# A change to a kernel

A Trainium2 kernel in raw Bass. Each change is traced through the code before it is run; then its result is given, and at the end why.

## The inputs

The reference program's inputs, by name, type and shape:

~~~text
x: float32 [64, 128, 256]
ctx_1024: float32 [64, 128, 256]
L0_xattn_igate_w: float32 [4, 768]
L0_xattn_igate_b: float32 [4]
L0_xattn_fgate_w: float32 [4, 768]
L0_xattn_fgate_b: float32 [4]
L0_xattn_out_w: float32 [256]
L0_ffn_weight: float32 [256, 256]
L1_xattn_Wq: float32 [256, 256]
L1_xattn_Wkv: float32 [256, 512]
L1_ffn_w_gate: float32 [1024, 256]
L1_ffn_w_up: float32 [1024, 256]
L1_ffn_w_down: float32 [256, 1024]
~~~

## The kernel

This version passes the check below. Parts that the changes do not touch are left out, as marked.

~~~python
from contextlib import ExitStack
import concourse.bass as bass
from concourse import mybir
P = 128
B = 64
E = 256
NH = 4
DH = E // NH
EC = E // P
GB = 4
NG = B // GB
INNER = 1024
IC = INNER // P
AUG = DH + 1
VG = E + 2 * NH + NH
BANKS = 8
LN_EPS = 1e-5
NORM_EPS = 1e-8
Q_EPS = 1e-5
ROUND = 12582912.0
OFFSET = 1536.0
CODE = 8388608.0 + 0x6600
ALU = mybir.AluOpType
ACT = mybir.ActivationFunctionType
AX = mybir.AxisListType
# ... lines 26 to 28 left out
STAGES = ("TB", "TC", "DX", "MB", "QK", "T1", "F0", "W0", "UA", "TX", "UB", "WG", "VG", "T2", "SC",
          "TA", "GA", "WU", "WT", "O", "WD")
NEW = {"TC", "TX", "VG", "GA", "TA"}
MID = {"TB", "DX", "MB", "QK", "UA", "UB"}
OLD = {"T1", "F0", "T2", "SC", "WT", "O"}
WEIGHTS = {"W0", "WG", "WU", "WD"}
USES = {"KQ": 2, "GT": 1, "TB": 1, "TC": 2, "TX": 2, "UA": 2, "UB": 2, "TA": 1, "GA": 1, "MB": 1, "WS": 1, "W0": 1, "WG": 2, "WU": 2,
        "WD": 2}
def uses(stages):
    return [(s, i) for s in stages for i in range(USES.get(s, GB))]
def stages(*groups):
    return [s for s in STAGES if any(s in g for g in groups)]
FIRST = uses(("TC", "TX", "VG", "KQ", "GT", "GA", "WS", "TA"))
SECOND, BODY, NEXT, LAST = (uses(stages(*g)) for g in ((NEW, MID, WEIGHTS), (NEW, MID, OLD), (MID, OLD), (OLD,)))
ROUNDS = len(BODY) // BANKS
assert len(BODY) % BANKS == 0
def half(b):
    return ("UA" if b < GB // 2 else "UB"), b % (GB // 2)
class Banks:
    def __init__(self, order, start, before):
        count = [sum(1 for i in range(start) if i % BANKS == k) for k in range(BANKS)]
        self.at = {}
        self.stages = list(dict.fromkeys(stage for stage, _ in order))
        for i, use in enumerate(order):
            k = (start + i) % BANKS
            count[k] += 1
            self.at[use] = (k, count[k] + before)
    def __call__(self, stage, i=0):
        return self.at[(stage, i)]
def build(nc, x, ctx_in, ig_w, ig_b, fg_w, fg_b, out_w, w0, wq, wkv, w_gate, w_up, w_down, out):
    rows_q = nc.dram_tensor("rows_q", [B, P, E], BF16, kind="Internal").ap()
    with ExitStack() as ctx:
        def sb(name, shape, dt=F32):
            return ctx.enter_context(nc.sbuf_tensor(name, shape, dt))
        def sem(name):
            return ctx.enter_context(nc.semaphore(name))
        banks = ctx.enter_context(nc.psum_tensor("bank", [P, BANKS, 512], F32))
# ... lines 66 to 69 left out
        before = sb("before", [P, P])
# ... lines 71 to 82 left out
        WX = sb("WX", [P, EC, VG])
        WGQ = sb("WGQ", [P, EC, 2 * NH])
        gate_bias = sb("gate_bias", [P, 2 * NH])
        GT = sb("GT", [P, EC, E])
        W0T = sb("W0T", [P, EC, E])
        WGU = sb("WGU", [P, EC, 2, INNER], BF16)
        WD = sb("WD", [P, IC, E], F16)
# ... lines 90 to 123 left out
        D = sb("D", [P, GB, NH, P])
        C = sb("C", [P, GB, NH, P])
# ... lines 126 to 150 left out
        def flat(t):
            names = " ".join("abc"[:len(t.shape) - 1])
            return t[tuple(slice(None) for _ in t.shape)].rearrange(f"p {names} -> p ({names})")
        def rows(t, n, dt=F32):
            return flat(t).bitcast(dt).rearrange("p (r n) -> p r n", n=n) if dt != F32 else \
                flat(t).rearrange("p (r n) -> p r n", n=n)
# ... lines 157 to 170 left out
        c_in = [sem(f"c_in{p}") for p in range(2)]
        x_out = sem("x_out")
        stats = [sem(f"stats{i}") for i in range(4)]
        aggr = [sem(f"aggr{i}") for i in range(4)]
        veps = [sem(f"veps{i}") for i in range(4)]
        rstd = [sem(f"rstd{i}") for i in range(4)]
        qn_ready = sem("qn_ready")
        shift_ready = [sem(f"shift_ready{i}") for i in range(4)]
        mean_rstd = [sem(f"mean_rstd{i}") for i in range(4)]
        nrm_ready = [sem(f"nrm_ready{i}") for i in range(2)]
# ... lines 181 to 206 left out
        FB = 4
        fx = [xg[:, 0, :, :], xg[:, 1, :, :], cg[:, 0, :, :], cg[:, 1, :, :]]
        fn = raw[:, 0:GB, :]
        fr = raw[:, GB:2 * GB, :]
        famax = sb("famax", [P, FB])
        fainv = sb("fainv", [P, FB])
        fscale = sb("fscale", [P, FB])
# ... lines 214 to 231 left out
        f_out = [sem(f"f_out{p}") for p in range(2)]
        f_n = sem("f_n")
        f_am = sem("f_am")
        f_sc = sem("f_sc")
        f_r = sem("f_r")
        f_q = sem("f_q")
        x_turned = [sem(f"x_turned{s}") for s in range(FB)]
        q_out = sem("q_out")
        f_back = sem("f_back")
        f_hm = sem("f_hm")
# ... lines 242 to 254 left out
        def hold(name, eng, semaphore, value):
            eng.wait_ge(semaphore, value)
            eng.sem_inc(held[name], 1)
# ... lines 258 to 261 left out
        def grp(t, g):
            return t[bass.ds(g * GB, GB), :, :].rearrange("b s e -> s b e")
        def schedule(eng, turn):
            turn(Banks(FIRST, 0, 0), 0, None, None, None, None, 0, 0)
            turn(Banks(SECOND, len(FIRST), 0), 1, 0, None, None, None, 1, 1)
            start = len(FIRST) + len(SECOND)
            for z in range(NG - 2):
                y, w = (z - k if z >= k else None for k in (1, 2))
                turn(Banks(BODY, start, z * ROUNDS), z + 2, z + 1, z, y, w, z % 2, (z + 2) % 3)
            turn(Banks(NEXT, start, (NG - 2) * ROUNDS), None, NG - 1, NG - 2, NG - 3, NG - 4, 0, NG % 3)
            turn(Banks(LAST, start + len(NEXT), (NG - 2) * ROUNDS), None, None, NG - 1, NG - 2, NG - 3, 1, (NG + 1) % 3)
        def feed_forward(eng, turn, behind={}):
            def static(g):
                turn(g, g % 4, g == 0, g == NG - 1)
                if g in behind:
                    behind[g]()
            for g in range(3):
                static(g)
            with eng.Fori(0, NG // 4 - 2) as j:
                for p in range(4):
                    turn(4 * j + p + 3, (p + 3) % 4, False, False)
            for g in range(NG - 5, NG):
                static(g)
        @block.sync
        def _(sp):
# ... lines 287 to 300 left out
            def store(g):
                sp.wait_ge(x3_ready, GB * g + GB)
                sp.dma_start(grp(out, g), x3[:, :, :]).then_inc(x_out, 16)
            def load(g, p):
                sp.wait_ge(vaug_ready, GB * (g - 1))
                sp.dma_start(cg[:, p, :, :], grp(ctx_in, g)).then_inc(c_in[p], 16)
            def load_x(g, p):
                sp.wait_ge(x1_ready, g - 1)
                sp.dma_start(xg[:, p, :, :], grp(x, g)).then_inc(x_in[p], 16)
            sp.dma_start(xg[:, 1, :, :], grp(x, 1)).then_inc(x_in[1], 16)
            sp.dma_start(cg[:, 1, :, :], grp(ctx_in, 1)).then_inc(c_in[1], 16)
            load(2, 0)
            load_x(2, 0)
            with sp.Fori(0, NG // 2 - 2) as j:
                for p in range(2):
                    z = 2 * j + p
                    load(z + 3, 1 - p)
                    load_x(z + 3, 1 - p)
                    store(z)
            load(NG - 1, 1)
            load_x(NG - 1, 1)
            store(NG - 4)
            store(NG - 3)
            store(NG - 2)
            sp.wait_ge(x1_ready, NG)
            sp.wait_ge(vaug_ready, GB * NG)
            sp.wait_ge(x_out, 16 * (NG - 1))
            sp.wait_ge(q_out, 16 * (NG - 2) + 16)
            def rows_turned(b, s):
                sp.dma_start_transpose(fqT[:, s, :, :], rows_q[b, :, :] if isinstance(b, int) else
                                       rows_q[bass.ds(b, 1), :, :].rearrange("o s e -> (o s) e")).then_inc(x_turned[s], 16)
            for b in range(FB):
                rows_turned(b, b)
            for g in range(4):
                sp.dma_start(fx[g], grp(out, g)).then_inc(f_in[g], 16)
            store(NG - 1)
            def written():
                sp.wait_ge(q_out, 16 * NG + 16)
                sp.wait_ge(x_out, 16 * NG)
            def turn(g, p, first, last):
                for s in range(FB):
                    i = FB * g + s
                    if not last:
                        hold("sp", sp, u_full, i + 1)
                        rows_turned(i + FB, s)
                    if s == FB - 1 and not first:
                        sp.wait_ge(f_done, FB * g)
                        sp.dma_start(grp(out, g - 1), fo[(p + 1) % 2][:, :, :]).then_inc(f_out[(p + 1) % 2], 16)
                        if not (isinstance(g, int) and g + 3 >= NG):
                            q = (p + 3) % 4
                            sp.dma_start(fx[q], grp(out, g + 3)).then_inc(f_in[q], 16)
            feed_forward(sp, turn, {NG - 5: written})
            sp.wait_ge(f_done, B)
            sp.dma_start(grp(out, NG - 1), fo[1][:, :, :]).then_inc(f_out[1], 16)
            for p in range(2):
                sp.wait_ge(f_out[p], 8 * NG + 16)
        @block.tensor
        def _(pe):
            pe.wait_ge(consts, 1)
            pe.wait_ge(wprep, 1)
            for c in range(EC):
                pe.transpose(ps[6][:, 8 * c:8 * c + 8], grow[:, c * P:(c + 1) * P], ident[0:8, 0:8])
                mm = pe.transpose(ps[6][:, 16 + 8 * c:24 + 8 * c], gsum[:, c * P:(c + 1) * P], ident[0:8, 0:8])
            mm.then_inc(wpe, 1)
            pe.matmul(ps[7][:, 0:8], ones[0:1, :], brow[:, :], start=True, stop=True)
            pe.matmul(ps[7][:, 128:128 + E], ones[0:1, :], orow[:, :], start=True, stop=True).then_inc(wpe, 1)
            def turn(bank, n, m, z, y, w, p, r):
                q = 1 - p
                def open_(stage, i=0):
                    k, value = bank(stage, i)
                    pe.wait_ge(clear[k], value)
                    return ps[k]
                def shut(mm, stage, i=0):
                    mm.then_inc(full[bank(stage, i)[0]], 1)
                def moved(stage, i=0):
                    k, value = bank(stage, i)
                    pe.wait_ge(clear[k], value + 1)
                for stage in bank.stages:
                    if stage == "QK":
                        for pair in range(GB // 2):
                            o = [open_("QK", 2 * pair + odd) for odd in range(2)]
                            for i in range(GB):
                                b, c = 2 * pair + i // 2, i % 2
                                mm = [pe.matmul(o[odd][:, i * P:(i + 1) * P],
                                                qcT[q][odd * DH:(odd + 1) * DH, EC + c, b, :],
                                                qcT[q][odd * DH:(odd + 1) * DH, c, b, :],
                                                start=True, stop=True) for odd in range(2)]
                            for odd in range(2):
                                shut(mm[odd], "QK", 2 * pair + odd)
                    if stage == "WS":
                        o = open_("WS")
                        pe.wait_ge(wprep, 5)
                        shut(pe.matmul(o[:, 0:4], ones[:, :], part_abs[:, :], start=True, stop=True), "WS")
                    if stage in WEIGHTS:
                        k = ("W0", "WG", "WU", "WD").index(stage)
# ... lines 396 to 408 left out
                    if stage == "DX":
                        pe.wait_ge(spl_ready, m + 1)
                        if isinstance(m, int) and m == 0:
                            pe.wait_ge(ready, 1)
                        o = [open_("DX", b) for b in range(GB)]
                        tile = [slice(32 * b, 32 * b + 32) for b in range(GB)]
                        for b in range(GB):
                            pe.matmul(o[b][:, :], spl[q][tile[b], :], pick[tile[b], :, :],
                                      start=True, stop=False, skip_group_check=True)
                        for h in range(NH):
                            mm = [pe.matmul(o[b][:, h * P:(h + 1) * P], unpick[tile[b], h, :], spl[q][tile[b], :],
                                            start=False, stop=True, skip_group_check=True) for b in range(GB)]
                        for b in range(GB):
                            shut(mm[b], "DX", b)
# ... lines 423 to 440 left out
                    if stage in ("TA", "TB"):
                        rows_at, turned = (0, qcT[p]) if stage == "TA" else (1, qcT[q])
                        o = open_(stage)
                        if isinstance(n, int) and n == 0:
                            moved("GT")
                        for c in range(EC):
# ... lines 447 to 468 left out
                    if stage == "VG":
                        if isinstance(n, int) and n == 0:
                            pe.wait_ge(wcopy, 2)
                            pe.wait_ge(wload[6], 16)
                        for b in range(GB):
# ... lines 474 to 476 left out
                            for c in range(EC):
                                pe.matmul(o[:, 0:VG], qcT[p][:, EC + c, b, :], WX[:, c, :],
                                          start=(c == 0), stop=False, skip_group_check=True)
                            for c in range(EC):
                                mm = pe.matmul(o[:, E:E + 2 * NH], qcT[p][:, c, b, :], WGQ[:, c, :],
                                               start=False, stop=(c == EC - 1), skip_group_check=True)
                            shut(mm, "VG", b)
                    if stage == "GA":
# ... lines 485 to 487 left out
                        ig = igr[:, :, :].rearrange("p b r -> p (b r)")
                        pe.matmul(o[:, 0:P], lf, before[:, :], start=True, stop=False)
                        pe.matmul(o[:, 0:P], ig, ident[:, :], start=False, stop=True)
                        shut(pe.matmul(o[:, P:2 * P], lf, upto[:, :], start=True, stop=True), "GA")
                    if stage == "MB":
                        o = open_("MB")
                        pe.wait_ge(m_ready, m + 1)
                        picked = ident[:, :].rearrange("p (b j) -> p b j", j=32)[:, :, NH:2 * NH]
                        shut(pe.matmul(o[:, 0:16], mT[:, :], picked, start=True, stop=True), "MB")
                    if stage in ("UA", "UB"):
                        for b in range(GB):
# ... lines 499 to 506 left out
                            for h in range(NH):
                                mm = pe.matmul(o[:, h * AUG:(h + 1) * AUG], C[:, b, h, :],
                                               vaug[q][:, b, h, :], start=True, stop=True)
                            shut(mm, *half(b))
                    if stage in ("T1", "T2"):
# ... lines 512 to 539 left out
                    if stage == "O":
                        for b in range(GB):
                            o = open_("O", b)
                            moved("WT", b)
                            shut(pe.matmul(o[:, 0:E], ewT[:, b, :], vg[(r + 1) % 3][:, b, 0:E],
                                           start=True, stop=True), "O", b)
            schedule(pe, turn)
            pe.wait_ge(phase1, 2)
            def gate_up(i, s, g):
                pe.wait_ge(x_turned[s], 16 * g + 16)
                for which, (k, clear_k, full_k) in enumerate(((bG, g_clear, g_full), (bU, u_clear, u_full))):
                    pe.wait_ge(clear_k, i + 1)
                    for half in range(2):
                        for c in range(EC):
                            mm = pe.matmul(ps[k + half], fqT[:, s, c, :],
                                           WGU[:, c, which, half * 512:(half + 1) * 512],
                                           start=(c == 0), stop=(c == EC - 1))
                    mm.then_inc(full_k, 1)
            def product_rows(i, s):
                pe.wait_ge(f_hr, i + 1)
                pe.wait_ge(h_clear, i + 1)
                for c in range(IC):
                    mm = pe.transpose(bank_h[s % 2][:, c * P:(c + 1) * P], fhr_low[:, s % 2, c * P:(c + 1) * P], ident_h[:, :])
                mm.then_inc(h_full, 1)
            def down(i, s):
                pe.wait_ge(o_clear, i + 1)
                o = ps[bO + s % 2]
                pe.wait_ge(h_clear, i + 3)
                for c in range(IC):
                    mm = pe.matmul(o[:, 0:E], fhT[:, s % 2, c * P:(c + 1) * P], WD[:, c, :],
                                   start=(c == 0), stop=(c == IC - 1))
                mm.then_inc(o_full, 1)
            def ffn_turn(g, p, first, last):
                for s in range(FB):
                    i = FB * g + s
                    gate_up(i, s, g)
                    if s > 1 or not first:
                        product_rows(i - 2, s + 2)
                    if s > 2 or not first:
                        down(i - 3, s + 1)
            feed_forward(pe, ffn_turn)
            product_rows(B - 2, 2)
            down(B - 3, 1)
            product_rows(B - 1, 3)
            down(B - 2, 2)
            down(B - 1, 3)
        @block.scalar
        def _(act):
            act.preload_act_table_set("natural_log_exp_and_others")
            act.wait_ge(wpe, 1)
            for c in range(EC):
                act.activation(WGQ[:, c, :], ps[6][:, 8 * c:8 * c + 8], ACT.Copy, scale=8.0)
                a = act.activation(WX[:, c, E:E + 8], ps[6][:, 16 + 8 * c:24 + 8 * c], ACT.Copy)
            a.then_inc(wcopy, 1)
            act.wait_ge(wpe, 2)
            act.activation(gate_bias[:, :], ps[7][:, 0:8], ACT.Copy)
            act.activation(head_scale[:, :], ps[7][:, 128:128 + E], ACT.Copy, bias=1.0).then_inc(wcopy, 1)
            def scale_rows(y, batches):
                if 0 in batches:
                    act.wait_ge(f_sc, 3 * y + 3)
                    if not isinstance(y, int) or y > 0:
                        act.wait_ge(f_q, y)
                for b in batches:
                    act.activation(fr[:, b, :], fn[:, b, :], ACT.Identity, scale=fs127[:, b:b + 1],
                                   bias=magic[:, 0:1]).then_inc(f_r, 1)
            def normalise_rows(y):
                act.wait_ge(shift_ready[3], y + 1)
                if not isinstance(y, int) or y > 0:
                    act.wait_ge(f_r, GB * y)
                for b in range(GB):
                    act.activation(fn[:, b, :], x3[:, b, :], ACT.Identity, scale=rs[3][:, b:b + 1],
                                   bias=shift[3][:, b:b + 1]).then_inc(f_n, 1)
            def whole_rows(g):
                act.wait_ge(f_r, GB * g + GB)
                act.wait_ge(q_out, 16 * g + 16)
                act.activation(fq[:, :, :], fr, ACT.Copy, bias=-CODE).then_inc(f_q, 1)
            def store_rows(g):
                act.wait_ge(f_q, g + 1)
                act.dma_start(grp(rows_q, g), fq[:, :, :]).then_inc(q_out, 16)
            def last_rows_normalised():
                whole_rows(NG - 2)
                normalise_rows(NG - 1)
                store_rows(NG - 2)
            def last_rows_stored():
                scale_rows(NG - 1, range(GB))
                whole_rows(NG - 1)
                store_rows(NG - 1)
            def turn(bank, n, m, z, y, w, p, r):
                q = 1 - p
                def filled(stage, i=0):
                    k, value = bank(stage, i)
                    act.wait_ge(full[k], value)
                    return ps[k], clear[k]
                def normalise(i, src, group, done):
                    act.wait_ge(shift_ready[i], group + 1)
                    for b in range(GB):
                        act.activation(nrm[:, b, :], src[:, b, :], ACT.Identity, scale=rs[i][:, b:b + 1],
                                       bias=shift[i][:, b:b + 1]).then_inc(done, 1)
                def turned_copies(stage, dst):
                    for b in range(GB):
                        o, done = filled(stage, b)
                        act.activation(dst[:, b, :], o[:, 0:E], ACT.Copy).then_inc(done, 1)
                def half_copies(stage, first):
                    for i in range(GB // 2):
                        o, done = filled(stage, i)
                        act.activation(qcT[p][:, first:first + EC, 2 * i:2 * i + 2, :],
                                       o[:, :].rearrange("p (c b s) -> p c b s", c=EC, b=2), ACT.Copy).then_inc(done, 1)
                def key_copy(stage, dst):
                    o, done = filled(stage)
                    act.activation(dst, o[:, :], ACT.Copy).then_inc(done, 1)
                def weight_copies(stage):
                    for i in range(USES[stage]):
                        o, done = filled(stage, i)
                        dst = (flat(W0T) if stage == "W0" else WGU[:, i, 0, :] if stage == "WG" else
                               WGU[:, i, 1, :] if stage == "WU" else flat(WD)[:, i * INNER:(i + 1) * INNER])
                        act.activation(dst, o.bitcast(F16)[:, 0:(2 * E if stage == "W0" else INNER)],
                                       ACT.Copy).then_inc(done, 1)
                def products_out(stage):
                    for b in range(GB):
                        if half(b)[0] != stage:
                            continue
                        o, done = filled(*half(b))
                        v = o[:, 0:NH * AUG].rearrange("p (h d) -> p h d", h=NH)
                        act.activation(us[:, b, :, :], v, ACT.Copy)
                        act.activation(usq[:, b, :, :], v[:, :, 0:DH], ACT.Square).then_inc(done, 1)
                def vg_copy(b):
                    o, done = filled("VG", b)
                    act.activation(vg[r][:, b, :], o[:, 0:VG], ACT.Copy).then_inc(done, 1)
                weights = isinstance(m, int) and m == 0
                starting = isinstance(n, int) and n == 0
                if z is not None:
                    normalise(1, x1, z, nrm_ready[0])
# ... lines 672 to 686 left out
                if n is not None:
                    act.wait_ge(shift_ready[0], n + 1)
                    for b in range(GB):
                        act.activation(qn[:, b, :], xg[:, p, b, :], ACT.Identity, scale=rs[0][:, b:b + 1],
                                       bias=shift[0][:, b:b + 1]).then_inc(qn_ready, 1)
                if w is not None:
                    whole_rows(w)
                if m is not None:
                    products_out("UA")
# ... lines 696 to 699 left out
                if w is not None:
                    store_rows(w)
                if weights:
                    weight_copies("WG")
                if y is not None:
                    normalise_rows(y)
                if n is not None:
                    vg_copy(0)
# ... lines 708 to 728 left out
                if y is not None:
                    scale_rows(y, (0, 1))
                if z is not None:
                    for b in range(GB):
# ... lines 733 to 749 left out
                    weight_copies("WD")
                if y is not None:
                    scale_rows(y, (2, 3))
            schedule(act, turn)
            act.sem_inc(phase1, 1)
            act.wait_ge(phase1, 2)
            def silu(i, s, g, p):
                if s == 0:
                    act.wait_ge(f_back, g + 1)
                act.wait_ge(g_full, i + 1)
                act.activation(fsil[:, s % 2, :], gate, ACT.Silu, scale=fback[:, p, s % FB, 0:1]).then_inc(g_clear, 1)
            def product_t(i, s):
                act.wait_ge(h_full, i + 1)
                act.activation(fhT[:, s % 2, :], bank_h[s % 2], ACT.Copy, bias=-OFFSET).then_inc(h_clear, 1)
            def scale_out(i, s):
                act.wait_ge(f_hback, i + 1)
                act.wait_ge(o_full, i + 1)
                if not isinstance(i, int) or i > 1:
                    act.wait_ge(f_done, i - 1)
                act.activation(fy[:, s % 2, :], ps[bO + s % 2][:, 0:E], ACT.Identity,
                               scale=hback[:, s % FB:s % FB + 1]).then_inc(o_clear, 1)
            def ffn_turn(g, p, first, last):
                for s in range(FB):
                    i = FB * g + s
                    silu(i, s, g, p % 2)
                    if s > 1 or not first:
                        product_t(i - 2, s + 2)
                    if s > 2 or not first:
                        scale_out(i - 3, s + 1)
            feed_forward(act, ffn_turn, {0: last_rows_normalised, 2: last_rows_stored})
            product_t(B - 2, 2)
            scale_out(B - 3, 1)
            product_t(B - 1, 3)
            scale_out(B - 2, 2)
            scale_out(B - 1, 3)
        @block.gpsimd
        def _(pool):
            pool.memset(ident[:, :], 0.0)
            pool.memset(ident_h[:, :], 0.0)
            pool.memset(upto[:, :], 1.0)
            pool.memset(before[:, :], 1.0)
            pool.memset(minus_half[:, :], -0.5)
            pool.memset(magic[:, :], CODE)
            pool.memset(zero[:, :], 0.0)
            pool.memset(ones[:, :], 1.0)
            pool.memset(nlf[:, :, :], 0.0)
            pool.memset(igr[:, :, :], 0.0)
            for p in range(2):
                pool.memset(vaug[p][:, :, :, DH:AUG], 1.0)
            for c in range(EC):
                last = pool.memset(WX[:, c, E + 2 * NH:VG], 0.0)
            last.then_inc(sel0, 1)
            pool.wait_ge(sel0, 1)
            for c in range(EC):
                for k in range(2):
                    last = pool.memset(WX[k * DH:(k + 1) * DH, c, E + 2 * NH + 2 * c + k:E + 2 * NH + 2 * c + k + 1],
                                       1.0 / DH)
            last.then_inc(sel0, 1)
            pool.wait_ge(sel0, 2)
# ... lines 809 to 815 left out
            def power(i, group):
                pool.wait_ge(veps[i], group + 1)
                pool.tensor_tensor(rs[i][:, :], ve[i][:, :], minus_half[:, 0:GB], ALU.pow).then_inc(rstd[i], 1)
            def shifts(i, group):
                pool.wait_ge(rstd[i], group + 1)
                pool.tensor_tensor(shift[i][:, :], mv[i][:, :, 0], rs[i][:, :], ALU.mult).then_inc(mean_rstd[i], 1)
                pool.wait_ge(mean_rstd[i], group + 1)
                pool.tensor_tensor(shift[i][:, :], zero[:, 0:GB], shift[i][:, :],
                                   ALU.subtract).then_inc(shift_ready[i], 1)
            def cut(bank, pair):
                for b in (2 * pair, 2 * pair + 1):
                    k, value = bank("DX", b)
                    hold("pool", pool, clear[k], value + 1)
                    pool.affine_select(out=D[:, b, :, :], in_=D[:, b, :, :], compare_op=ALU.is_ge, fill=0.0,
                                       base=0, pattern=[[0, NH], [1, P]], channel_multiplier=-1).then_inc(d_cut, 1)
            def turn(bank, n, m, z, y, w, p, r):
                def scale_heads(b):
                    k, value = bank(*half(b))
                    pool.wait_ge(clear[k], value + 1)
                    pool.tensor_tensor(hh[:, b, :].rearrange("p (h d) -> p h d", h=NH), us[:, b, :, 0:DH],
                                       head_scale[:, :].rearrange("p (h d) -> p h d", h=NH),
                                       ALU.mult).then_inc(h_scaled, 1)
                if m is not None:
                    cut(bank, 0)
                    cut(bank, 1)
                if n is not None:
                    power(0, n)
                    shifts(0, n)
                if y is not None:
                    power(3, y)
                    shifts(3, y)
                if m is not None:
                    scale_heads(0)
                    scale_heads(1)
                if z is not None:
                    power(2, z)
                    shifts(2, z)
                if m is not None:
                    scale_heads(2)
                    scale_heads(3)
                    pool.wait_ge(h_var, m + 1)
                    pool.tensor_tensor(hr[:, :], hv[:, :], minus_half[:, :], ALU.pow).then_inc(h_rstd, 1)
                if n is not None:
                    for b in range(GB):
                        k, value = bank("VG", b)
                        pool.wait_ge(clear[k], value + 1)
                        mean = vg[r][:, b, E + 2 * NH:VG].unsqueeze(2).broadcast_to([P, NH, DH])
                        pool.tensor_tensor(vaug[p][:, b, :, 0:DH], cg[:, p, b, :].rearrange("p (h d) -> p h d", h=NH),
                                           mean, ALU.subtract).then_inc(vaug_ready, 1)
                if m is not None:
                    power(1, m)
                    shifts(1, m)
                if m is None and z is not None:
                    power(3, z)
                    shifts(3, z)
            schedule(pool, turn)
            def scale_back(i, s):
                if not isinstance(i, int) or i > 3:
                    pool.wait_ge(o_clear, i - 1)
                hold("pool", pool, f_hstep, i + 1)
                pool.tensor_scalar(hback[:, s % FB:s % FB + 1], hstep7[:, s % FB:s % FB + 1], mean_abs[:, 3:4], 1.0,
                                   ALU.mult, ALU.mult).then_inc(f_hback, 1)
            def ffn_round(i, s):
                if not isinstance(i, int) or i > 1:
                    pool.wait_ge(h_full, i - 1)
                hold("pool", pool, f_hs, i + 1)
                pool.tensor_scalar(fhr[:, s % 2, :], fh[:, s % 2, :], hscale[:, s % FB:s % FB + 1], CODE,
                                   ALU.mult, ALU.add).then_inc(f_hr, 1)
            def ffn_out(i, s, g, p):
                if s == 0:
                    pool.wait_ge(f_out[p % 2], 8 * (g - p % 2) + 16)
                    pool.wait_ge(f_in[p], 4 * (g - p) + 16)
                pool.wait_ge(o_clear, i + 3)
                pool.tensor_tensor(fo[p % 2][:, s, :], fy[:, s % 2, :], fx[p][:, s, :], ALU.add).then_inc(f_done, 1)
            def ffn_turn(g, p, first, last):
                for s in range(FB):
                    i = FB * g + s
                    scale_back(i, s)
                    ffn_round(i, s)
                    if s > 2:
                        ffn_out(i - 3, s - 3, g, p)
                    elif not first:
                        ffn_out(i - 3, s + 1, g - 1, (p - 1) % 4)
            pool.wait_ge(phase1, 2)
            feed_forward(pool, ffn_turn)
            for s in range(1, FB):
                ffn_out(B - FB + s, s, NG - 1, 3)
        @block.vector
        def _(dve):
            for k in range(BANKS):
                dve.sem_inc(clear[k], 1)
            for freed, spare in ((g_clear, 1), (u_clear, 1), (h_clear, 2), (o_clear, 2)):
                dve.sem_inc(freed, spare)
            dve.sem_inc(q_out, 16)
            for p in range(2):
                dve.sem_inc(f_out[p], 16)
            chain = [0]
            def link(ins):
                chain[0] += 1
                ins.then_inc(hstep, 1)
                dve.wait_ge(hstep, chain[0])
            def statistics(i, src, group):
                for b in range(GB):
                    dve.bn_stats(st[i][:, b, :], src[:, b, :]).then_inc(stats[i], 1)
                hold("dve", dve, stats[i], GB * group + GB)
                for b in range(GB):
                    dve.bn_aggr(mv[i][:, b, :], st[i][:, b, :]).then_inc(aggr[i], 1)
                dve.wait_ge(aggr[i], GB * group + GB)
                dve.tensor_scalar(ve[i][:, :], mv[i][:, :, 1], LN_EPS, 64.0 if i == 0 else 1.0,
                                  ALU.add, ALU.mult).then_inc(veps[i], 1)
            def part_sum(n):
                dve.wait_ge(wload[2 + n], 16)
                dve.tensor_reduce(part_abs[:, n:n + 1], w_raw[n], AX.XY, ALU.add,
                                  apply_absolute_value=True).then_inc(wprep, 1)
            def means(bank):
                k, value = bank("WS")
                dve.wait_ge(full[k], value)
                dve.tensor_scalar(mean_abs[:, 0:1], ps[k][:, 0:1], 1.0 / (E * E), Q_EPS, ALU.mult, ALU.max)
                link(dve.tensor_scalar(mean_abs[:, 1:4], ps[k][:, 1:4], 1.0 / (INNER * E), Q_EPS, ALU.mult, ALU.max))
                link(dve.reciprocal(mean_inv[:, :], mean_abs[:, :]))
                dve.sem_inc(clear[k], 1)
            def ternary(n):
                link(dve.tensor_scalar(w_raw[n], w_raw[n], mean_inv[:, n:n + 1], ROUND, ALU.mult, ALU.add))
                link(dve.tensor_scalar(w_raw[n], w_raw[n], ROUND, 1.0, ALU.subtract, ALU.min))
                dve.tensor_scalar(w_tern[n], w_raw[n], -1.0, None, ALU.max).then_inc(tern, 1)
            def row_steps(y):
                dve.wait_ge(f_n, GB * y + GB)
                dve.tensor_reduce(famax[:, :], fn[:, :, :], AX.X, ALU.max,
                                  apply_absolute_value=True).then_inc(f_am, 1)
                dve.wait_ge(f_am, y + 1)
                dve.tensor_scalar(fscale[:, :], famax[:, :], Q_EPS, None, ALU.max).then_inc(f_sc, 1)
                dve.wait_ge(f_sc, 3 * y + 1)
                dve.reciprocal(fainv[:, :], fscale[:, :]).then_inc(f_sc, 1)
                for k in range(2):
                    dve.tensor_scalar(back[:, bass.ds(y * GB, GB), k], fscale[:, :], mean_abs[:, 1 + k:2 + k],
                                      1.0 / 127.0, ALU.mult, ALU.mult).then_inc(fsc1, 1)
                dve.wait_ge(f_sc, 3 * y + 2)
                dve.tensor_scalar(fs127[:, :], fainv[:, :], 127.0, None, ALU.mult).then_inc(f_sc, 1)
            dve.wait_ge(x_in[0], 16)
            statistics(0, xg[:, 0, :, :], 0)
            dve.wait_ge(wload[0], 80)
            dve.tensor_tensor(gsum[:, :], grow[:, E:2 * E], grow[:, 2 * E:3 * E], ALU.add).then_inc(wprep, 1)
            dve.wait_ge(consts, 1)
            link(dve.tensor_reduce(row_is[:, :], ident[:, :].rearrange("p (b j) -> p j b", j=32), AX.X, ALU.add))
            link(dve.tensor_reduce(row_of[:, :, :].rearrange("p t h -> p (t h)"),
                                   row_is[:, 0:24].rearrange("p (k r) -> p r k", r=2 * NH), AX.X, ALU.add))
            dve.tensor_reduce(below[:, 0:1], row_is[:, 8:24], AX.X, ALU.add, negate=True)
            dve.tensor_reduce(below[:, 1:2], row_is[:, 16:24], AX.X, ALU.add, negate=True)
            link(dve.tensor_reduce(kind[:, :], row_of[:, :, :], AX.X, ALU.add))
            link(dve.tensor_tensor(keep[:, :], kind[:, 1:2], kind[:, 0:1], ALU.subtract))
            dve.tensor_scalar(running[:, :], ones[:, :], keep[:, 0:1], 3.0e38, ALU.mult, ALU.mult)
            dve.tensor_copy(pick[:, :, :], row_of[:, 0, :].unsqueeze(2).broadcast_to([P, NH, P]))
            link(dve.tensor_scalar(unpick[:, :, :], row_of[:, 1, :].unsqueeze(2).broadcast_to([P, NH, P]), -1.0, None,
                                   ALU.mult))
            dve.sem_inc(ready, 1)
            for n in range(3):
                part_sum(n)
            def turn(bank, n, m, z, y, w, p, r):
                q = 1 - p
                def filled(stage, i=0):
                    k, value = bank(stage, i)
                    dve.wait_ge(full[k], value)
                    return ps[k], clear[k]
                def moved(stage, i):
                    k, value = bank(stage, i)
                    dve.wait_ge(clear[k], value + 1)
                def cut_product(pair):
                    dve.wait_ge(d_cut, GB * m + 2 * pair + 2)
                    for odd in range(2):
                        o, done = filled("QK", 2 * pair + odd)
                        view = [t[:, 2 * pair:2 * pair + 2, odd::2, :] for t in (C, D)]
                        dve.tensor_tensor(view[0], o[:, :].rearrange("p (b h s) -> p b h s", b=2, h=2),
                                          view[1], ALU.mult).then_inc(done, 1)
                weights = isinstance(m, int) and m == 0
                rep = [P, GB, 6, NH]
                if n is not None and not (isinstance(n, int) and n == 0):
                    dve.wait_ge(x_in[p], 8 * (n - p) + 16)
                    statistics(0, xg[:, p, :, :], n)
# ... lines 994 to 1009 left out
                if m is not None:
                    for b in range(GB):
                        moved(*half(b))
                        dve.tensor_reduce(hvar[:, 4 * b:4 * b + 4], usq[:, b, :, :], AX.X, ALU.add).then_inc(u_copied, 1)
                    sums = us[:, :, :, DH:AUG].rearrange("p b h o -> p (b h o)")
                    dve.scalar_tensor_tensor(out=hn[:, :], in0=sums, scalar=-1.0, in1=sums,
                                             op0=ALU.mult, op1=ALU.max).then_inc(hchain, 1)
                    dve.wait_ge(hchain, 5 * m + 1)
                    dve.tensor_tensor(he[:, :], hn[:, :], thr[q][:, :], ALU.max).then_inc(hchain, 1)
                    dve.wait_ge(hchain, 5 * m + 2)
                    dve.tensor_scalar(hn[:, :], he[:, :], NORM_EPS, 1e18, ALU.add, ALU.min).then_inc(hchain, 1)
# ... lines 1021 to 1028 left out
                if y is not None:
                    row_steps(y)
                if weights:
                    k, value = bank("WG", 1)
                    dve.wait_ge(full[k], value)
                    ternary(3)
                if n is not None:
# ... lines 1036 to 1041 left out
                    dve.wait_ge(gstep, 4 * n + 2)
                    dve.tensor_tensor(gabs[:, :, :], gates[:, :, NH:], gneg[:, :, :], ALU.max).then_inc(gstep, 1)
                    dve.tensor_copy(igr[:, :, 0:24].rearrange("p b (k h) -> p b k h", h=NH),
                                    gates[:, :, 0:NH].unsqueeze(2).broadcast_to(rep)).then_inc(g_ready, 1)
                    dve.tensor_scalar(gneg[:, :, :], gneg[:, :, :], 0.0, None, ALU.max).then_inc(gstep, 1)
                if isinstance(n, int) and n == 0:
                    part_sum(3)
                if n is not None:
# ... lines 1050 to 1054 left out
                if z is not None:
                    for b in range(GB):
                        k, value = bank("SC", b)
                        dve.wait_ge(full[k], value)
                        dve.tensor_reduce(negmax[:, b:b + 1], ps[k][:, 0:P], AX.X, ALU.max,
                                          negate=True).then_inc(maxed, 1)
                if m is not None:
                    dve.wait_ge(h_rstd, m + 1)
# ... lines 1063 to 1072 left out
                if n is not None:
                    moved("GA", 0)
                    dve.tensor_tensor_scan(out=am_run[:, :], data0=running[:, :], data1=am[:, :], initial=-3.0e38,
                                           op0=ALU.min, op1=ALU.max).then_inc(am_ready, 1)
                    dve.wait_ge(am_ready, n + 1)
                    dve.tensor_copy(hi_b[:, :], am_run[:, :]).then_inc(sstep, 1)
                    dve.wait_ge(sstep, 3 * n + 1)
                    dve.scalar_tensor_tensor(out=r1[:, :], in0=hi_b[:, :], scalar=below[:, 0:1],
                                             in1=am_run[:, :], op0=ALU.mult, op1=ALU.add).then_inc(sstep, 1)
                    dve.wait_ge(sstep, 3 * n + 2)
                    dve.tensor_copy(mid_b[:, :], r1[:, :]).then_inc(sstep, 1)
                    dve.wait_ge(sstep, 3 * n + 3)
                    dve.scalar_tensor_tensor(out=spl[p][:, :], in0=mid_b[:, :], scalar=below[:, 1:2],
                                             in1=r1[:, :], op0=ALU.mult, op1=ALU.add).then_inc(spl_ready, 1)
                    dve.tensor_tensor(mT[:, :], ncs[:, :], am_run[:, :], ALU.subtract).then_inc(m_ready, 1)
                if z is not None:
                    moved("SC", GB - 1)
                    dve.reciprocal(einv[:, :], esum[:, :]).then_inc(inved, 1)
                    dve.wait_ge(inved, z + 1)
                    if not isinstance(z, int) or z > 0:
                        dve.wait_ge(x_out, 16 * z)
                    for b in range(GB):
                        o, done = filled("O", b)
                        dve.scalar_tensor_tensor(out=x3[:, b, :], in0=o[:, 0:E], scalar=einv[:, b:b + 1],
                                                 in1=x2[:, b, :], op0=ALU.mult, op1=ALU.add).then_inc(done, 1)
                    moved("O", GB - 1)
                    dve.sem_inc(x3_ready, GB)
                if m is None and z is not None:
                    statistics(3, x3, z)
                if isinstance(n, int) and n == 0:
                    means(bank)
                    ternary(0)
            schedule(dve, turn)
            dve.sem_inc(phase1, 1)
            def scales(g, p):
                dve.wait_ge(fsc1, 2 * g + 2)
                dve.tensor_copy(fback[:, p, :, :], back[:, bass.ds(g * FB, FB), :]).then_inc(f_back, 1)
            def ffn_mul(i, s, g, p):
                if s == 0:
                    dve.wait_ge(f_back, g + 1)
                dve.wait_ge(u_full, i + 1)
                dve.wait_ge(g_clear, i + 2)
                if not isinstance(i, int) or i > 1:
                    dve.wait_ge(f_hr, i - 1)
                dve.scalar_tensor_tensor(out=fh[:, s % 2, :], in0=up, scalar=fback[:, p, s % FB, 1:2],
                                         in1=fsil[:, s % 2, :], op0=ALU.mult, op1=ALU.mult).then_inc(u_clear, 1)
                dve.wait_ge(u_clear, i + 2)
                dve.tensor_reduce(hmax[:, s % FB:s % FB + 1], fh[:, s % 2, :], AX.X, ALU.max,
                                  apply_absolute_value=True).then_inc(f_hm, 1)
            def row_scale(i, s):
                dve.wait_ge(f_hm, i + 1)
                if not isinstance(i, int) or i > 3:
                    dve.wait_ge(f_hback, i - 3)
                dve.tensor_scalar(hstep7[:, s % FB:s % FB + 1], hmax[:, s % FB:s % FB + 1], Q_EPS, 1.0 / 127.0,
                                  ALU.max, ALU.mult).then_inc(f_hstep, 1)
                dve.wait_ge(f_hstep, i + 1)
                dve.reciprocal(hscale[:, s % FB:s % FB + 1], hstep7[:, s % FB:s % FB + 1]).then_inc(f_hs, 1)
            scales(0, 0)
            def ffn_turn(g, p, first, last):
                for s in range(FB):
                    i = FB * g + s
                    ffn_mul(i, s, g, p % 2)
                    row_scale(i, s)
                    if s == 1 and not last:
                        scales(g + 1, 1 - p % 2)
            feed_forward(dve, ffn_turn, {1: lambda: row_steps(NG - 1)})
_INS = ['x', 'ctx_1024', 'L0_xattn_igate_w', 'L0_xattn_igate_b', 'L0_xattn_fgate_w', 'L0_xattn_fgate_b',
        'L0_xattn_out_w', 'L0_ffn_weight', 'L1_xattn_Wq', 'L1_xattn_Wkv', 'L1_ffn_w_gate', 'L1_ffn_w_up',
        'L1_ffn_w_down']
_OUTS = [((64, 128, 256), 'float32')]
def kernel(**inputs):
    import numpy as _np
    import concourse.bacc as _bacc
    from concourse import mybir as _mybir
    from concourse.bass_utils import run_bass_kernel_spmd as _run
    nc = _bacc.Bacc("TRN2", target_bir_lowering=False, num_devices=1)
    arrays, args = {}, []
    for name in _INS:
        a = _np.ascontiguousarray(inputs[name])
        arrays[f"in_{name}_dram"] = a
        args.append(nc.dram_tensor(f"in_{name}_dram", a.shape, _mybir.dt.from_np(a.dtype), kind="ExternalInput").ap())
    for i, (shape, dtype) in enumerate(_OUTS):
        dt = _mybir.dt.from_np(_np.dtype(dtype))
        args.append(nc.dram_tensor(f"out_{i}_dram", shape, dt, kind="ExternalOutput").ap())
    build(nc, *args)
    r = _run(nc, [arrays], core_ids=[0])
    return r.results[0]["out_0_dram"]
~~~

## The check

Each version is built for the chip and then run in the instruction-level simulator with its race detector on. The run must end, and the outputs must be finite and agree with the reference within bounds. A version can fail by a data race, a semaphore race, a deadlock, NaN or inf, wrong values, a read of memory that it has not written, or a refusal by the build. The simulator fills memory that was never written with NaN and refuses most reads of bytes that still belong to an earlier tile.

## Change 1, to the kernel above

~~~diff
--- before.py
+++ after.py
@@ -349,7 +349,7 @@
                         if not (isinstance(g, int) and g + 3 >= NG):
                             q = (p + 3) % 4
                             sp.dma_start(fx[q], grp(out, g + 3)).then_inc(f_in[q], 16)
-            feed_forward(sp, turn, {NG - 5: written})
+            feed_forward(sp, turn, {NG - 3: written})
             sp.wait_ge(f_done, B)
             sp.dma_start(grp(out, NG - 1), fo[1][:, :, :]).then_inc(f_out[1], 16)
             for p in range(2):
@@ -602,11 +602,12 @@
                 for b in batches:
                     act.activation(fr[:, b, :], fn[:, b, :], ACT.Identity, scale=fs127[:, b:b + 1],
                                    bias=magic[:, 0:1]).then_inc(f_r, 1)
-            def normalise_rows(y):
-                act.wait_ge(shift_ready[3], y + 1)
-                if not isinstance(y, int) or y > 0:
-                    act.wait_ge(f_r, GB * y)
-                for b in range(GB):
+            def normalise_rows(y, batches=range(GB)):
+                if 0 in batches:
+                    act.wait_ge(shift_ready[3], y + 1)
+                    if not isinstance(y, int) or y > 0:
+                        act.wait_ge(f_r, GB * y)
+                for b in batches:
                     act.activation(fn[:, b, :], x3[:, b, :], ACT.Identity, scale=rs[3][:, b:b + 1],
                                    bias=shift[3][:, b:b + 1]).then_inc(f_n, 1)
             def whole_rows(g):
@@ -616,14 +617,20 @@
             def store_rows(g):
                 act.wait_ge(f_q, g + 1)
                 act.dma_start(grp(rows_q, g), fq[:, :, :]).then_inc(q_out, 16)
-            def last_rows_normalised():
-                whole_rows(NG - 2)
-                normalise_rows(NG - 1)
-                store_rows(NG - 2)
-            def last_rows_stored():
-                scale_rows(NG - 1, range(GB))
-                whole_rows(NG - 1)
-                store_rows(NG - 1)
+            def last_rows(i):
+                if i == 1:
+                    whole_rows(NG - 2)
+                if i == 2:
+                    store_rows(NG - 2)
+                if 2 <= i < 2 + GB:
+                    normalise_rows(NG - 1, (i - 2,))
+                late = i - FB * (NG - 4)
+                if 0 <= late < GB:
+                    scale_rows(NG - 1, (late,))
+                if late == GB:
+                    whole_rows(NG - 1)
+                if late == GB + 1:
+                    store_rows(NG - 1)
             def turn(bank, n, m, z, y, w, p, r):
                 q = 1 - p
                 def filled(stage, i=0):
@@ -776,7 +783,9 @@
                         product_t(i - 2, s + 2)
                     if s > 2 or not first:
                         scale_out(i - 3, s + 1)
-            feed_forward(act, ffn_turn, {0: last_rows_normalised, 2: last_rows_stored})
+                    if isinstance(i, int):
+                        last_rows(i)
+            feed_forward(act, ffn_turn)
             product_t(B - 2, 2)
             scale_out(B - 3, 1)
             product_t(B - 1, 3)
@@ -938,19 +947,26 @@
                 link(dve.tensor_scalar(w_raw[n], w_raw[n], mean_inv[:, n:n + 1], ROUND, ALU.mult, ALU.add))
                 link(dve.tensor_scalar(w_raw[n], w_raw[n], ROUND, 1.0, ALU.subtract, ALU.min))
                 dve.tensor_scalar(w_tern[n], w_raw[n], -1.0, None, ALU.max).then_inc(tern, 1)
-            def row_steps(y):
-                dve.wait_ge(f_n, GB * y + GB)
-                dve.tensor_reduce(famax[:, :], fn[:, :, :], AX.X, ALU.max,
-                                  apply_absolute_value=True).then_inc(f_am, 1)
-                dve.wait_ge(f_am, y + 1)
+            def row_max(y, batches):
+                some = slice(batches[0], batches[-1] + 1)
+                dve.wait_ge(f_n, GB * y + batches[-1] + 1)
+                dve.tensor_reduce(famax[:, some], fn[:, some, :], AX.X, ALU.max,
+                                  apply_absolute_value=True).then_inc(f_am, len(batches))
+            def row_scales(y):
+                dve.wait_ge(f_am, GB * y + GB)
                 dve.tensor_scalar(fscale[:, :], famax[:, :], Q_EPS, None, ALU.max).then_inc(f_sc, 1)
                 dve.wait_ge(f_sc, 3 * y + 1)
                 dve.reciprocal(fainv[:, :], fscale[:, :]).then_inc(f_sc, 1)
+            def row_back(y):
                 for k in range(2):
                     dve.tensor_scalar(back[:, bass.ds(y * GB, GB), k], fscale[:, :], mean_abs[:, 1 + k:2 + k],
                                       1.0 / 127.0, ALU.mult, ALU.mult).then_inc(fsc1, 1)
                 dve.wait_ge(f_sc, 3 * y + 2)
                 dve.tensor_scalar(fs127[:, :], fainv[:, :], 127.0, None, ALU.mult).then_inc(f_sc, 1)
+            def row_steps(y):
+                row_max(y, range(GB))
+                row_scales(y)
+                row_back(y)
             dve.wait_ge(x_in[0], 16)
             statistics(0, xg[:, 0, :, :], 0)
             dve.wait_ge(wload[0], 80)
@@ -1107,6 +1123,13 @@
             def scales(g, p):
                 dve.wait_ge(fsc1, 2 * g + 2)
                 dve.tensor_copy(fback[:, p, :, :], back[:, bass.ds(g * FB, FB), :]).then_inc(f_back, 1)
+            def last_rows(i):
+                if 6 <= i < 6 + GB:
+                    row_max(NG - 1, (i - 6,))
+                if i == 6 + GB:
+                    row_scales(NG - 1)
+                if i == 7 + GB:
+                    row_back(NG - 1)
             def ffn_mul(i, s, g, p):
                 if s == 0:
                     dve.wait_ge(f_back, g + 1)
@@ -1135,7 +1158,9 @@
                     row_scale(i, s)
                     if s == 1 and not last:
                         scales(g + 1, 1 - p % 2)
-            feed_forward(dve, ffn_turn, {1: lambda: row_steps(NG - 1)})
+                    if isinstance(i, int):
+                        last_rows(i)
+            feed_forward(dve, ffn_turn)
 _INS = ['x', 'ctx_1024', 'L0_xattn_igate_w', 'L0_xattn_igate_b', 'L0_xattn_fgate_w', 'L0_xattn_fgate_b',
         'L0_xattn_out_w', 'L0_ffn_weight', 'L1_xattn_Wq', 'L1_xattn_Wkv', 'L1_ffn_w_gate', 'L1_ffn_w_up',
         'L1_ffn_w_down']
~~~

### Trace

1. The hunks in order.
 - SP: `written` moves from after turn NG-5 to after turn NG-3. It touches `q_out`, `x_out`, the order on `rows_q` and on `out`.
 - ACT: `normalise_rows` takes a batch list. It touches `fn`, `x3`, `f_n`.
 - ACT: `last_rows(i)` replaces `last_rows_normalised` and `last_rows_stored`. It touches `fq`, `fr`, `fn`, `rows_q`, `f_q`, `f_r`, `q_out`.
 - ACT: `ffn_turn` calls `last_rows(i)` when `i` is an int, and `behind` goes.
 - DVE: `row_steps` splits into `row_max`, `row_scales`, `row_back`. `f_am` now counts GB per group.
 - DVE: `last_rows(i)` replaces `row_steps(NG - 1)` after turn 1.

2. Turn numbers. NG = 16 and FB = GB = 4. `feed_forward` gives ints for g = 0, 1, 2. The loop runs j = 0, 1 with p = 0..3, so g = 3..10 with a register-based `i`. Then g = 11..15 are ints again. So `i` is an int in 0..11 and 44..63.

3. Does every piece of the last rows get issued?
 - ACT: i = 1 `whole_rows(14)`, i = 2 `store_rows(14)`, i = 2..5 `normalise_rows(15, (i-2,))`.
 - ACT late part: `late = i - 48`, so scales at i = 48..51, `whole_rows(15)` at 52, `store_rows(15)` at 53.
 - DVE: `row_max` at 6..9, `row_scales` at 10, `row_back` at 11.
 All fall in int turns, each once.

4. `f_am` counts. In phase 1, `row_max(y, range(4))` adds 4 and `row_scales` waits `GB * y + GB`. Group 0 gives 4, group 7 gives 32, group 14 gives 60. The last group adds 1 four times, to reach 64, and the wait is 64. `some` is `slice(0, 4)` for the full range and one column for a single batch; `fn[:, some, :]` reduced over X gives `[P, 1]` for `famax[:, some]`. The shapes agree. The increment of 4 on a compute instruction is unusual, and the Trainium skill says only that compute semaphores step by 1; the printed code already adds GB and 16 through `sem_inc`. This is a small doubt about the build.

5. `row_max(15, (b,))` waits `f_n` at 60 + b + 1. ACT raises `f_n` to 61 at i = 2 and 64 at i = 5, in batch order. The write to `fn[:, 0, :]` follows `wait_ge(f_r, 60)`, carried by batch 0, so group 14's scaling has read the whole of `fn`. `shift_ready[3]` is waited for at 16 by that same batch. Batches 1 to 3 follow on the same engine. No gap.

6. Late scaling on ACT. At i = 48, batch 0 waits `f_sc` at 48, raised by `row_back(15)` at DVE i = 11, and `f_q` at 15, raised by `whole_rows(14)`. Then `fr` is free and `fs127` is ready. `whole_rows(15)` waits `f_r` at 64 and `q_out` at 256, then `store_rows(15)` waits `f_q` at 16. `scales(15, ...)` at turn 14 waits `fsc1` at 32, reached at DVE i = 11. These chains hold.

7. Can the new spacing close a cycle? SP waits in `written` after turn 13 for `q_out` at 272. That needs ACT to pass i = 53, hence `gate_up(53)`. The rows of group 13 for it (batches 52..55) were turned in SP turn 12. `g_clear` and `u_clear` come from earlier rows. ACT's `scale_out` waits on `f_hback` and `f_done` of rows near 50, whose `fx` and `fo` were loaded or stored in turns before 13. Nothing there needs SP beyond `written`. No deadlock.

8. What did `written` protect? It has two waits: `q_out` at 272 (all 16 row stores landed) and `x_out` at 256 (all 16 stores to `out` landed). Before the loop of transposes SP has only `wait_ge(x_out, 16 * (NG - 1))` = 240 and `wait_ge(q_out, 240)`. With the initial 16 in `q_out`, 240 means row stores 0..13. `x_out` at 240 means stores 0..14.

9. Reads of `rows_q`. SP turn g issues `rows_turned(i + FB, s)`, i.e. the batches of group g + 1. Turn 12 reads group 13, covered. Turn 13 reads batches 56..59, group 14, whose store ACT issues at i = 2. The first wait for that store on SP is now after turn 13, so no SP wait covers it. Is there an indirect order?
 - ACT waits `q_out` at 256 in `whole_rows(15)`, after `silu(52)` at i = 52.
 - SP's batch 56 is held on `u_full` at 53, from `gate_up(52)`. That waits `g_clear` at 53; with the spare 1 this is `silu(51)`, before ACT's wait.
 - Batch 57 is held on `u_full` at 54, which reaches back to `silu(52)`. This still precedes `whole_rows(15)`.
 - Batch 58 reaches back to `silu(53)`, after the wait, and is ordered.
 So the transposes of batches 56 and 57 are unordered with the ACT-issued write of `rows_q` group 14. Issuing on ACT is not completion, and the Trainium skill's DMA page on bandwidth and descriptors says only the full completion count orders a dependent DMA.

10. Reads of `out`. In turn g at s = 3, SP issues `sp.dma_start(fx[q], grp(out, g + 3))`. Turn 11 reads group 14, covered by `x_out` at 240. Turn 12 reads group 15, whose only writer before is `store(NG - 1)`, issued by SP ahead of turn 0. In the old code `written` stood between turns 11 and 12, exactly before this load. Now nothing waits for `x_out` at 256 first: DVE's waits stop at 16 * 15 = 240. The same queue gives no order between the store's write and the load's read; that page names this case. This is a second unordered pair in DRAM, and it comes earlier in the program.

11. Other buffers. `fn`, `fr` and `x3` were live through early feed-forward turns already. `fr` now stays live to i = 52, and whether a left-out allocation shares it is not visible (lines 214 to 231 left out). The printed buffers `fx` use `xg` and `cg`, not `raw`.

12. Weighing. The counts, shapes and progress of the split work are sound. Moving `written` by two turns uncovers `grp(out, 15)` at turn 12 and `rows_q` batches 56 and 57 at turn 13. In time the stores probably land long before, so values would likely be right, but a happens-before detector should report a DRAM race. The first met is the load of `out` group 15 against `store(NG - 1)`; if the detector orders one queue's DMAs, the ACT-to-SP pair remains. The forecast is a data race.

Verdict before the run: it fails with a data race (chance of passing: 14 in 100).

### Result

The version failed with a data race.

~~~text
RaceCondition: Single-core race (core 0)
READ(rows_q) without proper synchronization with prior op WRITE(rows_q) that updates q_out to 256, but this READ only waited on q_out >= 240. Both are SDMA packets (numbered per (queue, engine) ring, over the whole run, in the order their producers registered them): prior is packets on HWDGE queue of Activation (qActDynamicHW) engines 0,1,2,3,4,5,6,7,8,9,10,11,12,13,14,15 (#14 on engine 0); current is packets on HWDGE queue of SP (qSPDynamicHW) engines 0,1,2,3,4,5,6,7,8,9,10,11,12,13,14,15 (#144 on engine 0): different DMA queues, and nothing but a waited semaphore orders packets across queues [cut]
Prior Instruction I-7654 : ACT DMACopy wait:S[f_q]>=15 out=[dt.bfloat16@rows_q_set+1835008:[[256, 128], [32768, 4], [1, 256]]] in=[dt.bfloat16@fq_set:[[1024, 128], [256, 4], [1, 256]]] queue=qActDynamicHW mode=Copy oob_is_err=True cce_op=AluOpType.bypass single_packet=False ant_dge_precooked=True  update:S[q_out]+=16
Current Instruction I-482 :  SP DmaTransposeAnt out=[dt.bfloat16@fqT_set:[[1024, 128], [128, 2], [1, 128]]] in=[dt.bfloat16@rows_q_set+1835008:[[256, 128], [1, 256]]] tile_src_rows=16 tile_src_cols=128  update:S[x_turned0]+=16
~~~

## Trying a fix

Step 9 found this fault. Offset 1835008 is 56 * 32768, so the reader is the transpose of batch 56 in SP turn 13, and `q_out` 256 marks row store 14. SP has waited only for 240. The message does not name step 10's `out` group 15 pair; a repair must cover both.

~~~diff
--- before.py
+++ after.py
@@ -336,5 +336,5 @@
             store(NG - 1)
             def written():
-                sp.wait_ge(q_out, 16 * NG + 16)
+                sp.wait_ge(q_out, 16 * (NG - 1) + 16)
                 sp.wait_ge(x_out, 16 * NG)
             def turn(g, p, first, last):
@@ -350,5 +350,5 @@
                             q = (p + 3) % 4
                             sp.dma_start(fx[q], grp(out, g + 3)).then_inc(f_in[q], 16)
-            feed_forward(sp, turn, {NG - 3: written})
+            feed_forward(sp, turn, {NG - 5: written, NG - 3: lambda: sp.wait_ge(q_out, 16 * NG + 16)})
             sp.wait_ge(f_done, B)
             sp.dma_start(grp(out, NG - 1), fo[1][:, :, :]).then_inc(f_out[1], 16)
~~~

After turn 11 SP waits for `q_out` 256 and `x_out` 256, ahead of both uncovered reads; after turn 13 it waits for 272, ahead of group 15's transposes. ACT issues store 15 only behind its own wait for 256, so the first count is exact. Store 14 comes at i = 2 and store 15 at i = 53, whose rows are turned in turn 12, so no cycle appears. The left-out aliases and the unusual `f_am` step remain small risks. Chance of passing: 91 in 100.

The patched version passed the check.

The run confirms that waits for `q_out` 256 after turn 11 and 272 after turn 13 pass, though the patched version was not run on a chip. This cures the race and keeps the split ACT and DVE work; only group 15's wait stays moved. "a repair must cover both" is not shown: no message named `out`, and no run tested the restored `x_out` placement alone. After turn 12 would also serve for `q_out` 256.

## Why change 1 failed

A DMA that reads what an earlier DMA wrote, on the same queue or another, has to be ordered after that write's completion, normally by a wait for its full completion count ahead of it, on its own engine or through a chain of waits that leads to it. The rule stands in the Trainium skill's page "DMA: Bandwidth & Descriptors". Before the change, `written` stood after turn 11 and waited for the last row store, which covered the earlier ones too. A chip gives no guarantee here, but ACT issues the store at row 2 and SP reads after row 52, so stale rows are unlikely; not run.

The trace in hindsight. The forecast of a data race was right. Step 9 decided it.

Step 12 is false in its ranking: "The first met is the load of `out` group 15". The message names `rows_q`, although that load stands earlier on SP, in turn 12.

Step 10's "nothing waits for `x_out` at 256 first" is true, but that does not make the pair unordered. One ring alone does not order a read after an earlier write. However, a completion increment lands after every earlier write of its engine. `store(NG - 1)` precedes the transposes of turn 0 on SP, and those transposes likely use the same 16 engines. PE waits for their `x_turned` counts before it raises `u_full`, which SP holds on before turn 12. That path likely orders the load. The patched version waits for `x_out` 256 after turn 11, so it does not settle the point.

Step 4's doubt about a compute increment of 4 is settled: the build accepted it. Step 11 left the aliasing of left-out buffers open; the passing run showed no fault there.

To carry over. When a wait that guards several DRAM reads is moved later, list each DMA read it now follows and compare the completion count of its writer with the last value waited for on that path, for every semaphore in the wait; then look for an indirect path before calling a pair unordered.
